# A change to a kernel

A Trainium2 kernel in raw Bass. Each change is traced through the code before it is run; then its result is given, and at the end why.

## The inputs

From the reference program:

~~~python
kernel_name = 'mk_gnn_resnorm_d2_gnn_r8_790b30'
~~~

The reference program's inputs, by name, type and shape:

~~~text
x: float32 [1250, 1024]
src: int32 [20000]
dst: int32 [20000]
L0_gnn_W_self0: float32 [1024, 1024]
L0_gnn_W_neigh0: float32 [1024, 1024]
L0_gnn_b0: float32 [1024]
L0_gnn_W_self1: float32 [1024, 1024]
L0_gnn_W_neigh1: float32 [1024, 1024]
L0_gnn_b1: float32 [1024]
L1_gnn_W: float32 [1024, 1024]
L1_gnn_b: float32 [1024]
~~~

## The kernel

This version passes the check below. Parts that the changes do not touch are left out, as marked.

~~~python
from contextlib import ExitStack
import concourse.bass as bass
from concourse import mybir
P = 128
PSUM_COLS = 512
WINDOW = 48
NO_NODE = 4095
SKIP = 1 << 22
KEY_SHIFT = 2048
EPS = 1e-5
F32 = mybir.dt.float32
F32R = mybir.dt.float32r
I32 = mybir.dt.int32
ACT = mybir.ActivationFunctionType
ALU = mybir.AluOpType
AX_X = mybir.AxisListType.X
def build(nc, x, src, dst, w_self0, w_neigh0, b0, w_self1, w_neigh1, b1, w_gcn, b_gcn, out):
    N, D = x.shape
    E = src.shape[0]
    NT = -(-N // P)
    LAST = N - (NT - 1) * P
    KD = D // P
    NC = D // PSUM_COLS
    EP = 125
    EC = E // EP
    BATCH = EC // NT
    SLOTS = 2
    PAIRS = NT // SLOTS
    BLOCK = NT * P
    CELLS = NT * P * BLOCK
    HALO = EC + 2 * WINDOW
    PAIR_KEYS = BLOCK // EC
    ZEROS = 2 * P
    KEY_LOAD = 1000
    assert E == EP * EC and EC % NT == 0 and NT % SLOTS == 0 and KD % SLOTS == 0
    assert E % KEY_LOAD == 0 and KEY_LOAD % PAIR_KEYS == 0 and KEY_LOAD <= D
    assert BATCH * WINDOW <= BLOCK and N < KEY_SHIFT - 1 and SKIP > CELLS
# ... lines 38 to 43 stand in the diff
            return ctx.enter_context(nc.sbuf_tensor(name, shape, dt))
        def sem(name):
            return ctx.enter_context(nc.semaphore(name))
        def dram(name, shape, dt=F32):
            return nc.dram_tensor(name, shape, dt, kind="Internal").ap()
# ... lines 49 to 54 stand in the diff
        u_hi = sb("u_hi", [P, NT, D], F32R)
        u_lo = sb("u_lo", [P, NT, D], F32R)
        w_hi = sb("w_hi", [P, KD, D], F32R)
        w_lo = sb("w_lo", [P, KD, D], F32R)
        xt_hi = sb("xt_hi", [P, SLOTS, D], F32R)
        xt_lo = sb("xt_lo", [P, SLOTS, D], F32R)
        adj = sb("adj", [P, SLOTS, BLOCK], F32R)
        ones = sb("ones", [P, 2], F32R)
        xin = sb("xin", [P, SLOTS, D], F32)
        raw = sb("raw", [P, SLOTS, D], F32)
        outb = sb("outb", [P, SLOTS, D], F32)
        bias = sb("bias", [P, D], F32)
        zeros = sb("zeros", [P, ZEROS], F32)
        ident = sb("ident", [P, P], F32)
        key = sb("key", [P, HALO], F32)
# ... lines 70 to 75 stand in the diff
        mult_slot = sb("mult_slot", [P, SLOTS, BATCH], F32)
        bad = sb("bad", [P, 4], F32)
        flag = sb("flag", [P, 2], I32)
        dinv = sb("dinv", [P, NT], F32)
        degc = sb("degc", [P, SLOTS], F32)
        dsum = sb("dsum", [P, NT], F32)
        dpart = sb("dpart", [P, SLOTS, NT], F32)
        dsqrt = sb("dsqrt", [P, NT], F32)
        dscale = sb("dscale", [P, NT], F32)
# ... lines 85 to 100 stand in the diff
        edges_in = sem("edges_in")
        halo_set = sem("halo_set")
        ident_zero = sem("ident_zero")
        ident_ready = sem("ident_ready")
        ones_ready = sem("ones_ready")
# ... lines 106 to 111 stand in the diff
        flag_ready = sem("flag_ready")
        keys_out = sem("keys_out")
        keys_in = sem("keys_in")
        keys_used = sem("keys_used")
        pair_eq = sem("pair_eq")
        pair_sum = sem("pair_sum")
        same = sem("same")
        batch_ready = sem("batch_ready")
        batch_copied = sem("batch_copied")
# ... lines 121 to 127 stand in the diff
        xt_turned = sem("xt_turned")
        xt_hi_done = sem("xt_hi_done")
        xt_lo_done = sem("xt_lo_done")
        w_hi_done = sem("w_hi_done")
        w_lo_done = sem("w_lo_done")
        w_used = sem("w_used")
        acc_full = sem("acc_full")
        acc_free = sem("acc_free")
        u_hi_done = sem("u_hi_done")
        u_lo_done = sem("u_lo_done")
        res_done = sem("res_done")
        deg_step = sem("deg_step")
        dsum_zero = sem("dsum_zero")
# ... lines 141 to 159 stand in the diff
        def rows(t):
            return LAST if isinstance(t, int) and t == NT - 1 else P
        def tiles(eng, body):
            with eng.Fori(0, PAIRS - 1) as i:
                for s in range(SLOTS):
# ... lines 165 to 170 stand in the diff
            return buf[:, :, bass.ds(c * P, P)]
        block = ctx.enter_context(nc.Block())
# ... lines 173 to 195 stand in the diff
                    sp.wait_ge(dsum_part, NT)
# ... lines 197 to 261 stand in the diff
                            sp.wait_ge(scattered[s], 16 * EC // SLOTS)
# ... lines 263 to 269 stand in the diff
            for s in range(SLOTS):
                sp.wait_ge(stored[s], 16 * ((STORE[GCN_AGG] + 1) * PAIRS + 1))
        @block.gpsimd
        def _(pool):
            nc.gpsimd.memset(e_dst[0:EP, :], NO_NODE).then_inc(halo_set, 1)
            nc.gpsimd.memset(e_src[0:EP, :], NO_NODE).then_inc(halo_set, 1)
# ... lines 276 to 280 left out
            pool.wait_ge(zeros_ready, 1)
            def clear(table, done):
# ... lines 283 to 289 stand in the diff
                    if scattered_before or not isinstance(i, int):
# ... lines 291 to 297 stand in the diff
                    for j in range(BATCH):
                        pool.indirect_dma_start(
                            table, bass.IndirectOffsetOnAxis(ap=idx_slot[0:EP, s, j:j + 1], axis=0),
                            mult_slot[0:EP, s, j:j + 1], None, bounds_check=CELLS - 1, oob_is_err=False,
                        ).then_inc(scattered[s], 16)
                for s in range(SLOTS):
                    batch(0, s)
# ... lines 305 to 310 stand in the diff
                pool.dma_start(keys_scr.rearrange("(p c) -> p c", c=EC), key[0:EP, WINDOW:WINDOW + EC]).then_inc(keys_out, 16)
                pool.wait_ge(keys_out, 16)
                spread = keys_scr.rearrange("(n k) -> n k", k=KEY_LOAD)
                with pool.Fori(0, E // KEY_LOAD) as n:
# ... lines 315 to 328 stand in the diff
                    act.wait_ge(wt_turned, c + 1)
# ... lines 330 to 344 stand in the diff
                elif q == SELF1:
                    act.wait_ge(res_done, t + 1)
                elif q == MEAN0:
                    act.wait_ge(relu_done, t + 1)
                else:
                    act.wait_ge(norm_done, (0 if q == MEAN1 else NT) + t + 1)
                n = rows(t) if q == GCN_AGG else P
                act.dma_start(results[q][bass.ds(t * P, n), :], outb[0:n, s, :]).then_inc(stored[s], 16)
            def evict(q, t, s):
                if q in (NEIGH0, NEIGH1):
                    act.wait_ge(acc_full, q * NT + t + 1)
                    nc.scalar.activation(row(u_hi, t), acc[:, s, :], ACT.Copy).then_inc(u_hi_done, 1)
                elif q == GCN_LIN:
                    act.wait_ge(acc_free, SLOTS + q * NT + t + 1)
                    nc.scalar.activation(row(u_hi, t), outb[:, s, :], ACT.Copy, scale=dscale[:, bass.ds(t, 1)]
                                         ).then_inc(u_hi_done, 1)
                else:
                    if q in (MEAN1, GCN_AGG):
                        act.wait_ge(mv_done, (0 if q == MEAN1 else NT) + t + 1)
                        nc.scalar.activation(std[:, s:s + 1], mv[:, s, 1:2], ACT.Sqrt, bias=eps[:, 0:1]).then_inc(std_done, 1)
                    store(q, t, s)
# ... lines 366 to 382 stand in the diff
                if q == MEAN0:
                    act.wait_ge(dsum_done, NT)
                    nc.scalar.activation(dsqrt[:, :], dsum[:, :], ACT.Sqrt, bias=1.0).then_inc(dsqrt_done, 1)
        @block.vector
        def _(dve):
            def turn_lo(l, t, s):
                dve.wait_ge(xt_hi_done, l * NT + t + 1)
                nc.vector.tensor_tensor(xt_lo[:, s, :], turned[:, :], xt_hi[:, s, :].bitcast(F32), ALU.subtract
                                        ).then_inc(xt_lo_done, 1)
            def split_lo(l, c, s):
                dve.wait_ge(w_hi_done, l * KD + c + 1)
                if l == LIN[GCN_LIN]:
# ... lines 395 to 401 stand in the diff
                def then_next(ins):
                    steps[0] += 1
                    ins.then_inc(prep, 1)
# ... lines 405 to 418 stand in the diff
                for index, r_hi, r_lo, s_hi, s_lo in ((idx_in, dst_hi, dst_lo, src_hi, src_lo),
                                                      (idx_out, src_hi, src_lo, dst_hi, dst_lo)):
                    at = index[0:EP, :]
                    then_next(nc.vector.scalar_tensor_tensor(at, s_hi, float(P), r_lo, ALU.mult, ALU.add))
                    then_next(nc.vector.scalar_tensor_tensor(at, s_lo, float(BLOCK), at, ALU.mult, ALU.add))
                    then_next(nc.vector.scalar_tensor_tensor(at, r_hi, float(P * BLOCK), at, ALU.mult, ALU.add))
                dve.wait_ge(bad_summed, 1)
# ... lines 426 to 431 stand in the diff
                            c = n * (KEY_LOAD // PAIR_KEYS) + m
                            eq = adj[0:EP, 1, :].rearrange("p (e k) -> p e k", k=PAIR_KEYS)
                            mine = key[0:EP, own].unsqueeze(2).broadcast_to([EP, EC, PAIR_KEYS])
                            all_of = bias[0:EP, bass.ds(m * PAIR_KEYS, PAIR_KEYS)].unsqueeze(1).broadcast_to([EP, EC, PAIR_KEYS])
# ... lines 436 to 448 stand in the diff
                own = key[0:EP, bass.ds(b * BATCH + WINDOW, BATCH)].unsqueeze(2).broadcast_to([EP, BATCH, WINDOW])
                for k, (first, found) in enumerate(((0, before), (WINDOW + 1, behind))):
                    near = windows(key[0:EP, bass.ds(b * BATCH + first, BATCH)])
                    nc.vector.tensor_tensor(eq, own, near, ALU.is_equal).then_inc(same, 1)
                    dve.wait_ge(same, b * STEPS + 2 * k + 1)
                    nc.vector.tensor_reduce(found, eq.bitcast(F32), AX_X, ALU.add).then_inc(same, 1)
                    dve.wait_ge(same, b * STEPS + 2 * k + 2)
                nc.vector.scalar_tensor_tensor(times, before, 1.0, behind, ALU.add, ALU.add).then_inc(same, 1)
                nc.vector.tensor_scalar(skip, before, 0.0, float(SKIP), ALU.is_gt, ALU.mult).then_inc(same, 1)
                dve.wait_ge(same, b * STEPS + 6)
# ... lines 459 to 464 stand in the diff
                return bass.AP(tensor=ap.tensor, offset=ap.offset, ap=[*ap.ap, [1, WINDOW]])
            def degrees(t, s):
                nc.vector.tensor_scalar(degc[:, s:s + 1], count[:, s, 0:1], 1.0, None, ALU.max).then_inc(deg_step, 1)
                dve.wait_ge(deg_step, 2 * t + 1)
                nc.vector.reciprocal(dinv[:, bass.ds(t, 1)], degc[:, s:s + 1]).then_inc(deg_step, 1)
# ... lines 470 to 472 left out
                nc.vector.tensor_tensor(dsum[:, :], dsum[:, :], dpart[:, s, :], ALU.add).then_inc(dsum_done, 1)
                dve.wait_ge(dsum_done, t + 1)
                dve.wait_ge(deg_step, 2 * t + 2)
            def norm(q, t, s):
                n = (0 if q == MEAN1 else NT) + t + 1
                for c in range(NC):
                    nc.vector.bn_stats(stats[:, s, c, :], outb[:, s, c * PSUM_COLS:(c + 1) * PSUM_COLS]).then_inc(stats_done, 1)
# ... lines 480 to 490 stand in the diff
                    dve.wait_ge(u_hi_done, (0 if q == NEIGH0 else NT) + t + 1)
                    nc.vector.tensor_tensor(row(u_lo, t), acc[:, s, :], row(u_hi, t).bitcast(F32), ALU.subtract).then_inc(acc_free, 1)
                    return
                dve.wait_ge(acc_full, q * NT + t + 1)
                if q in STORE:
                    dve.wait_ge(stored[s], 16 * (STORE[q] * PAIRS + pair + 1))
                elif q == GCN_LIN:
                    dve.wait_ge(stored[s], 16 * ((STORE[MEAN1] + 1) * PAIRS + 1))
                if q in biases:
                    dve.wait_ge(bias_full, 16 * (list(biases).index(q) + 1))
# ... lines 501 to 555 stand in the diff
                    if q in AGG and q + 1 in LIN and chunk is not None:
# ... lines 557 to 574 stand in the diff
                ins.then_inc(wt_turned, 1)
# ... lines 576 to 589 stand in the diff
                    for a, right in ((left[0], w_hi), (left[0], w_lo), (left[1], w_hi)):
                        for n in range(NC):
                            cols = slice(n * PSUM_COLS, (n + 1) * PSUM_COLS)
                            ins = nc.tensor.matmul(acc[:, s, cols], a, right[:, k, cols], start=(k == 0 and right is w_hi and a is left[0]),
                                                   stop=(k == KD - 1 and a is left[1]))
                    if k == KD - 1:
                        ins.then_inc(acc_full, 1)
                    elif s == SLOTS - 1:
                        ins.then_inc(w_used, 1)
            def aggregate(q, t, pair, s, chunk, exact):
                def typed(ap):
# ... lines 601 to 611 stand in the diff
                        nc.tensor.matmul(count[:, s, 0:2], a, typed(ones[0:n_k, :]), start=(k == 0), stop=(k == NT - 1))
                    for part in (u_hi, u_lo):
                        for n in range(NC):
                            cols = slice(n * PSUM_COLS, (n + 1) * PSUM_COLS)
                            ins = nc.tensor.matmul(acc[:, s, cols], a, typed(part[0:n_k, k, cols]),
                                                   start=(k == 0 and part is u_hi), stop=(k == NT - 1 and part is u_lo))
                ins.then_inc(acc_full, 1)
# ... lines 619 to 621 left out
            pe.wait_ge(ones_ready, 2)
            turn_tile(NEIGH0, 0, 0, 0)
            pe.wait_ge(bad_ready, 1)
            nc.tensor.matmul(count[0:1, 0, 0:1], bad[0:EP, 0:1], ones_f[0:EP, :], start=True, stop=True).then_inc(bad_summed, 1)
            for q in range(8):
                if q in LIN:
                    tiles(pe, lambda t, pair, s, chunk, q=q: linear(q, t, pair, s))
                    continue
# ... lines 630 to 637 stand in the diff
                    tiles(pe, lambda t, pair, s, chunk, q=q: aggregate(q, t, pair, s, chunk, False))
# ... lines 639 to 656 left out
~~~

## The check

Each version is built for the chip and then run in the instruction-level simulator with its race detector on. The run must end, and the outputs must be finite and agree with the reference within bounds. A version can fail by a data race, a semaphore race, a deadlock, NaN or inf, wrong values, a read of memory that it has not written, or a refusal by the build. The simulator fills memory that was never written with NaN and refuses most reads of bytes that still belong to an earlier tile. The race detector takes semaphore waits and drains, with what follows from them, as order. Queue order serves between TensorE's matmuls and transposes, except in the row-tile case below; on another engine it does not order a compute instruction's write after an earlier compute instruction's read, whatever the distance. It also counts as data races, when nothing orders them, two engines on one PSUM bank and 32-partition quadrant, reads included; two matmuls from different row tiles of one tiling mode into one bank and quadrant; and two Pool instructions in which different Q7 cores both read or both write the same 16 partitions, the cores being counted from each operand's start partition. A wait on an engine's compute instruction covers its earlier compute instructions. Most reads of SBUF or PSUM bytes last written under another tensor's name are refused, padding included.

## Change 1, to the kernel above

~~~diff
--- before.py
+++ after.py
@@ -38,6 +38,8 @@
     NEIGH0, SELF0, MEAN0, NEIGH1, SELF1, MEAN1, GCN_LIN, GCN_AGG = range(8)
     LIN = {NEIGH0: 0, SELF0: 1, NEIGH1: 2, SELF1: 3, GCN_LIN: 4}
     AGG = {MEAN0: 0, MEAN1: 1, GCN_AGG: 2}
+    TURN = {NEIGH0: 0, NEIGH1: 1, GCN_LIN: 2}
+    XIN = {NEIGH0: 0, MEAN0: 1, NEIGH1: 2, SELF1: 3, MEAN1: 4, GCN_LIN: 5, GCN_AGG: 6}
     STORE = {SELF0: 0, MEAN0: 1, SELF1: 2, MEAN1: 3, GCN_AGG: 4}
     with ExitStack() as ctx:
         def sb(name, shape, dt):
@@ -49,6 +51,8 @@
         self_scr = dram("self_scr", [NT * P, D])
         h_scr = dram("h_scr", [NT * P, D])
         y_scr = dram("y_scr", [NT * P, D])
+        xt_hi_scr = dram("xt_hi_scr", [NT * P, D])
+        xt_lo_scr = dram("xt_lo_scr", [NT * P, D])
         keys_scr = dram("keys_scr", [E])
         adj_in = dram("adj_in", [CELLS, 1])
         adj_out = dram("adj_out", [CELLS, 1])
@@ -70,6 +74,8 @@
         idx_in = sb("idx_in", [P, EC], I32)
         idx_out = sb("idx_out", [P, EC], I32)
         mult = sb("mult", [P, EC], F32)
+        loops = sb("loops", [P, EC], F32)
+        ones_nt = sb("ones_nt", [P, NT], F32)
         pairs = sb("pairs", [P, EC], F32)
         repeat = sb("repeat", [P, 4, BATCH], F32)
         idx_slot = sb("idx_slot", [P, SLOTS, BATCH], I32)
@@ -85,16 +91,18 @@
         stats = sb("stats", [P, SLOTS, NC, 6], F32)
         mv = sb("mv", [P, SLOTS, 2], F32)
         std = sb("std", [P, SLOTS], F32)
+        var = sb("var", [P, SLOTS], F32)
         rstd = sb("rstd", [P, SLOTS], F32)
         eps = sb("eps", [P, 1], F32)
         scrap_dve = sb("scrap_dve", [P, 1], F32)
         scrap_pool = sb("scrap_pool", [P, 1], F32)
         ones_f = sb("ones_f", [P, 1], F32)
-        e_dst = outb[:, 0, 0:HALO].bitcast(I32)
-        e_src = outb[:, 0, HALO:2 * HALO].bitcast(I32)
-        part = [outb[:, 1, i * EC:(i + 1) * EC].bitcast(I32) for i in range(4)]
-        sums = [outb[:, 0, 2 * HALO + i * EC:2 * HALO + (i + 1) * EC] for i in range(2)]
-        assert 2 * HALO + 2 * EC <= D and 4 * EC <= D
+        e_dst = bias[:, 0:HALO].bitcast(I32)
+        e_src = bias[:, HALO:2 * HALO].bitcast(I32)
+        e_part = [*(bias[:, 2 * HALO + i * EC:2 * HALO + (i + 1) * EC].bitcast(I32) for i in range(3)), mult[:, :].bitcast(I32)]
+        falls, long = (idx[:, :].bitcast(F32) for idx in (idx_in, idx_out))
+        assert 2 * HALO + 3 * EC <= D
+        raw_slots = [raw[:, 0, :], raw[:, 1, :], outb[:, 0, :], outb[:, 1, :]]
         acc = ctx.enter_context(nc.psum_tensor("acc", [P, SLOTS, D], F32))
         turned = ctx.enter_context(nc.psum_tensor("turned", [P, D], F32))
         count = ctx.enter_context(nc.psum_tensor("count", [P, SLOTS, PSUM_COLS], F32))
@@ -106,6 +114,7 @@
         zeros_ready = sem("zeros_ready")
         cleared_in = sem("cleared_in")
         cleared_out = sem("cleared_out")
+        diagonal_set = sem("diagonal_set")
         prep = sem("prep")
         bad_ready = sem("bad_ready")
         bad_summed = sem("bad_summed")
@@ -121,7 +130,9 @@
         scattered = [sem(f"scattered{s}") for s in range(SLOTS)]
         wt_turned = sem("wt_turned")
         xin_full = [sem(f"xin_full{s}") for s in range(SLOTS)]
-        raw_full = [sem(f"raw_full{s}") for s in range(SLOTS)]
+        raw_full = [sem(f"raw_full{s}") for s in range(2 * SLOTS)]
+        xt_stored = [sem(f"xt_stored{s}") for s in range(SLOTS)]
+        xt_full = [sem(f"xt_full{s}") for s in range(SLOTS)]
         adj_full = [sem(f"adj_full{s}") for s in range(SLOTS)]
         stored = [sem(f"stored{s}") for s in range(SLOTS)]
         bias_full = sem("bias_full")
@@ -141,19 +152,16 @@
         dsum_part = sem("dsum_part")
         dsum_done = sem("dsum_done")
         dsqrt_done = sem("dsqrt_done")
-        dscale_done = sem("dscale_done")
+        dscale_step = sem("dscale_step")
         relu_done = sem("relu_done")
-        loop_added = sem("loop_added")
-        z_done = sem("z_done")
         stats_done = sem("stats_done")
         mv_done = sem("mv_done")
         std_done = sem("std_done")
-        rstd_done = sem("rstd_done")
+        rstd_step = sem("rstd_step")
         norm_done = sem("norm_done")
         eps_ready = sem("eps_ready")
-        sources = {NEIGH0: x, SELF0: x, MEAN0: self_scr, NEIGH1: h_scr, SELF1: h_scr, MEAN1: self_scr,
-                   GCN_LIN: y_scr, GCN_AGG: y_scr}
-        made_by = {MEAN0: SELF0, NEIGH1: MEAN0, SELF1: MEAN0, MEAN1: SELF1, GCN_LIN: MEAN1, GCN_AGG: MEAN1}
+        sources = {NEIGH0: x, MEAN0: self_scr, NEIGH1: h_scr, SELF1: x, MEAN1: self_scr, GCN_LIN: y_scr, GCN_AGG: y_scr}
+        made_by = {MEAN0: SELF0, NEIGH1: MEAN0, MEAN1: SELF1, GCN_LIN: MEAN1, GCN_AGG: MEAN1}
         results = {SELF0: self_scr, MEAN0: h_scr, SELF1: self_scr, MEAN1: y_scr, GCN_AGG: out}
         weights = [w_neigh0, w_self0, w_neigh1, w_self1, w_gcn]
         biases = {SELF0: b0, SELF1: b1, GCN_LIN: b_gcn}
@@ -165,6 +173,15 @@
                     body(i * SLOTS + s, i, s, i * SLOTS + s)
             for s in range(SLOTS):
                 body(NT - SLOTS + s, PAIRS - 1, s, None)
+        def raw_slot(l, c):
+            return c % (2 * SLOTS) if l in (LIN[NEIGH0], LIN[SELF0], LIN[SELF1]) else c % SLOTS
+        def raw_count(l, c):
+            before = sum(raw_slot(m, d) == raw_slot(l, c) for m in range(l) for d in range(KD))
+            return before + sum(raw_slot(l, d) == raw_slot(l, c) for d in range(c + 1))
+        def raw_wait(l, c, s):
+            if isinstance(c, int):
+                return 16 * raw_count(l, c)
+            return 16 * raw_count(l, s) + 8 * (c - s)
         def row(buf, t):
             return buf[:, bass.ds(t, 1), :].rearrange("p a d -> p (a d)")
         def turned_part(buf, c):
@@ -173,23 +190,41 @@
         @block.sync
         def _(sp):
             def load_weights(l, c, s):
-                if l == LIN[GCN_LIN] and isinstance(c, int) and c < SLOTS:
-                    sp.wait_ge(res_done, NT - SLOTS + s + 1)
-                elif l > 0 or c >= SLOTS:
+                if not isinstance(c, int):
                     sp.wait_ge(w_lo_done, l * KD + c - SLOTS + 1)
-                sp.dma_start(raw[:, s, :], weights[l][bass.ds(c * P, P), :]).then_inc(raw_full[s], 16)
+                elif raw_slot(l, c) >= SLOTS and c < 2 * SLOTS:
+                    if l == LIN[SELF0]:
+                        sp.wait_ge(w_lo_done, LIN[SELF0] * KD)
+                    elif l == LIN[SELF1]:
+                        sp.wait_ge(stored[s % SLOTS], 16 * ((STORE[MEAN0] + 1) * PAIRS + 1))
+                elif raw_count(l, c) > 1:
+                    chunks = [m * KD + d for m in range(l + 1) for d in range(KD)
+                              if m * KD + d < l * KD + c and raw_slot(m, d) == raw_slot(l, c)]
+                    sp.wait_ge(w_lo_done, chunks[-1] + 1)
+                slot = s if not isinstance(c, int) else raw_slot(l, c)
+                sp.dma_start(raw_slots[slot], weights[l][bass.ds(c * P, P), :]).then_inc(raw_full[slot], 16)
             def load_tile(q, t, pair, s):
-                before, t_before = (q, t - SLOTS) if not isinstance(t, int) or t >= SLOTS else (q - 1, NT - SLOTS + s)
-                if before == GCN_AGG:
-                    sp.wait_ge(z_done, t_before + 1)
-                elif before in LIN:
-                    sp.wait_ge(xt_turned, LIN[before] * NT + t_before + 1)
+                before, t_before = q, t - SLOTS
+                if isinstance(t, int) and t < SLOTS:
+                    before = next((p for p in XIN if XIN[p] == XIN[q] - 1), None)
+                    t_before = NT - SLOTS + s
+                if before in TURN:
+                    sp.wait_ge(xt_turned, TURN[before] * NT + t_before + 1)
+                elif before == SELF1:
+                    sp.wait_ge(res_done, t_before + 1)
                 elif before in AGG:
                     sp.wait_ge(acc_free, SLOTS + before * NT + t_before + 1)
                 if q in made_by:
                     sp.wait_ge(stored[s], 16 * (STORE[made_by[q]] * PAIRS + pair + 2))
                 n = rows(t) if sources[q] is x else P
                 sp.dma_start(xin[0:n, s, :], sources[q][bass.ds(t * P, n), :]).then_inc(xin_full[s], 16)
+            def load_turned(q, t, s):
+                sp.wait_ge(acc_full, q * NT + t - SLOTS + 1)
+                if isinstance(t, int) and t < SLOTS:
+                    for b in range(SLOTS):
+                        sp.wait_ge(xt_stored[b], 16 + 32 * (TURN[q - 1] + 1) * PAIRS)
+                for scr, buf in ((xt_hi_scr, xt_hi), (xt_lo_scr, xt_lo)):
+                    sp.dma_start(buf[:, s, :].bitcast(F32), scr[bass.ds(t * P, P), :]).then_inc(xt_full[s], 16)
             def load_adj(q, t, s):
                 if isinstance(t, int) and t < SLOTS and q != MEAN0:
                     sp.wait_ge(acc_full, ({MEAN1: MEAN0, GCN_AGG: MEAN1}[q] + 1) * NT)
@@ -197,65 +232,48 @@
                 table = (adj_out if q == GCN_AGG else adj_in).rearrange("(a p b) o -> a p (b o)", p=P, b=BLOCK)
                 sp.dma_start(adj[:, s, :].bitcast(F32), table[bass.ds(t, 1), :, :].rearrange("a p b -> (a p) b")
                              ).then_inc(adj_full[s], 16)
-            def load_residual(t, s):
-                if isinstance(t, int) and t < SLOTS:
-                    sp.wait_ge(w_lo_done, (LIN[SELF1] + 1) * KD)
-                else:
-                    sp.wait_ge(res_done, t - SLOTS + 1)
-                n = rows(t)
-                sp.dma_start(raw[0:n, s, :], x[bass.ds(t * P, n), :]).then_inc(raw_full[s], 16)
             def load_bias(q):
                 if q == SELF0:
                     sp.wait_ge(flag_ready, 2)
                 else:
                     sp.wait_ge(acc_free, SLOTS + ({SELF1: SELF0, GCN_LIN: SELF1}[q] + 1) * NT)
                 sp.dma_start(bias[:, :], biases[q].rearrange("(a d) -> a d", a=1).broadcast_to([P, D])).then_inc(bias_full, 16)
-            def first_tiles(q):
-                for s in range(SLOTS):
-                    load_tile(q, s, 0, s)
-                    if q in AGG:
-                        load_adj(q, s, s)
-                        if q + 1 in LIN:
-                            load_weights(LIN[q + 1], s, s)
-                    if q == SELF1:
-                        load_residual(s, s)
+            def tile(q, t, pair, s):
+                if q in XIN:
+                    load_tile(q, t, pair, s)
+                if q in (SELF0, SELF1):
+                    load_turned(q, t, s)
+                if q in AGG:
+                    load_adj(q, t, s)
+                    if q + 1 in LIN and not (isinstance(t, int) and t >= KD):
+                        load_weights(LIN[q + 1], t, s)
             def other_tiles(q):
-                def body(t, pair, s):
-                    load_tile(q, t, pair, s)
-                    if q in AGG:
-                        load_adj(q, t, s)
-                        if q + 1 in LIN and not isinstance(t, int):
-                            load_weights(LIN[q + 1], t, s)
-                    if q == SELF1:
-                        load_residual(t, s)
                 with sp.Fori(1, PAIRS - 1) as i:
                     for s in range(SLOTS):
-                        body(i * SLOTS + s, i, s)
+                        tile(q, i * SLOTS + s, i, s)
                 for s in range(SLOTS):
-                    body(NT - SLOTS + s, PAIRS - 1, s)
+                    tile(q, NT - SLOTS + s, PAIRS - 1, s)
+            load_tile(NEIGH0, 0, 0, 0)
+            for c in range(2 * SLOTS):
+                load_weights(0, c, c)
             sp.wait_ge(halo_set, 2)
             for ids, where in ((dst, e_dst), (src, e_src)):
                 grid = ids.rearrange("(p c) -> p c", c=EC)
                 sp.dma_start(where[0:EP, WINDOW:WINDOW + EC], grid).then_inc(edges_in, 16)
                 sp.dma_start(where[1:EP, 0:WINDOW], grid[0:EP - 1, EC - WINDOW:EC]).then_inc(edges_in, 16)
                 sp.dma_start(where[0:EP - 1, WINDOW + EC:HALO], grid[1:EP, 0:WINDOW]).then_inc(edges_in, 16)
-            load_tile(NEIGH0, 0, 0, 0)
-            for c in range(KD):
-                load_weights(0, c, c % SLOTS)
-                if c == 1:
-                    load_tile(NEIGH0, 1, 0, 1)
+            for c in range(2 * SLOTS, KD):
+                load_weights(0, c, c)
+            load_tile(NEIGH0, 1, 0, 1)
             other_tiles(NEIGH0)
             for q in range(1, 8):
                 if q in LIN and q - 1 in LIN:
-                    for c in range(SLOTS):
+                    for c in range(2 * SLOTS):
                         load_weights(LIN[q], c, c)
-                    for s in range(SLOTS):
-                        load_tile(q, s, 0, s)
-                    for c in range(SLOTS, KD):
-                        load_weights(LIN[q], c, c % SLOTS)
-                    if q == SELF1:
-                        for s in range(SLOTS):
-                            load_residual(s, s)
+                    tile(q, 0, 0, 0)
+                    for c in range(2 * SLOTS, KD):
+                        load_weights(LIN[q], c, c)
+                    tile(q, 1, 0, 1)
                 else:
                     if q == MEAN0:
                         for s in range(SLOTS):
@@ -263,7 +281,8 @@
                     if q == GCN_AGG:
                         for s in range(SLOTS):
                             sp.wait_ge(scattered[s], 16 * EC)
-                    first_tiles(q)
+                    for s in range(SLOTS):
+                        tile(q, s, 0, s)
                 if q in biases:
                     load_bias(q)
                 other_tiles(q)
@@ -283,7 +302,7 @@
                 blocks = table.rearrange("(a p b) o -> a p (b o)", p=P, b=BLOCK)
                 for a in range(NT):
                     pool.dma_start(blocks[a].rearrange("p (c z) -> p c z", z=ZEROS), zeros[:, :].unsqueeze(1).broadcast_to([P, BLOCK // ZEROS, ZEROS])).then_inc(done, 16)
-            def scatter(table, cleared, index, scattered_before):
+            def scatter(table, cleared, index, counts, scattered_before):
                 def batch(i, s):
                     b = i * SLOTS + s
                     pool.wait_ge(batch_ready, b + 1)
@@ -291,7 +310,7 @@
                         pool.wait_ge(scattered[s], (i + scattered_before * PAIRS) * (16 * BATCH))
                     cols = bass.ds(b * BATCH, BATCH)
                     nc.gpsimd.tensor_copy(idx_slot[0:EP, s, :], index[0:EP, cols]).then_inc(batch_copied, 1)
-                    nc.gpsimd.tensor_copy(mult_slot[0:EP, s, :], mult[0:EP, cols]).then_inc(batch_copied, 1)
+                    nc.gpsimd.tensor_copy(mult_slot[0:EP, s, :], counts[0:EP, cols]).then_inc(batch_copied, 1)
                     pool.wait_ge(cleared, 16 * NT)
                     pool.wait_ge(batch_copied, (b + 1 + scattered_before * NT) * 2)
                     nc.gpsimd.tensor_tensor(scrap_pool[0:EP, :], mult_slot[0:EP, s, 0:1], mult_slot[0:EP, s, 0:1], ALU.add)
@@ -305,6 +324,9 @@
                 with pool.Fori(1, PAIRS) as i:
                     for s in range(SLOTS):
                         batch(i, s)
+            pool.wait_ge(ones_ready, 3)
+            pool.wait_ge(raw_full[raw_slot(0, KD - 1)], raw_wait(0, KD - 1, 0))
+            clear(adj_in, cleared_in)
             pool.wait_ge(flag_ready, 1)
             general = pool.value_load(flag[0:1, 0:1], min_val=0, max_val=1)
             with pool.If(general > 0):
@@ -315,14 +337,21 @@
                     pool.wait_ge(keys_used, n * (KEY_LOAD // PAIR_KEYS) + 1)
                     pool.dma_start(bias[0:EP, 0:KEY_LOAD], spread[bass.ds(n, 1), :].broadcast_to([EP, KEY_LOAD])
                                    ).then_inc(keys_in, 16)
-            clear(adj_in, cleared_in)
-            scatter(adj_in, cleared_in, idx_in, 0)
+            scatter(adj_in, cleared_in, idx_in, mult, 0)
             clear(adj_out, cleared_out)
-            scatter(adj_out, cleared_out, idx_out, 1)
+            pool.wait_ge(cleared_out, 16 * NT)
+            diagonal = bass.AP(tensor=adj_out.tensor, offset=0, ap=[[BLOCK + 1, P], [P * BLOCK + P, NT], [1, 1]])
+            pool.dma_start(diagonal, ones_nt[:, :].unsqueeze(2)).then_inc(diagonal_set, 16)
+            pool.wait_ge(diagonal_set, 16)
+            scatter(adj_out, cleared_out, idx_out, loops, 1)
         @block.scalar
         def _(act):
             def turn_hi(l, t, s):
                 act.wait_ge(xt_turned, l * NT + t + 1)
+                if l < TURN[GCN_LIN]:
+                    act.wait_ge(xt_stored[s], 16 + 32 * l * PAIRS + 16 * (t - s))
+                else:
+                    act.wait_ge(xt_stored[s], 16 + 32 * TURN[GCN_LIN] * PAIRS)
                 nc.scalar.activation(xt_hi[:, s, :], turned[:, :], ACT.Copy).then_inc(xt_hi_done, 1)
             def split_hi(l, c, s):
                 if l == LIN[GCN_LIN]:
@@ -330,15 +359,19 @@
                     nc.scalar.activation(turned_part(w_hi, c), turned[:, :].rearrange("p (k o) -> p k o", k=KD), ACT.Copy
                                          ).then_inc(w_hi_done, 1)
                     return
-                act.wait_ge(raw_full[s], 16 * ((l * KD + c) // SLOTS + 1) if isinstance(c, int)
-                            else 8 * (l * KD + c - s) + 16)
+                slot = raw_slot(l, c) if isinstance(c, int) else s
+                act.wait_ge(raw_full[slot], raw_wait(l, c, s))
                 if l == LIN[NEIGH1]:
                     act.wait_ge(acc_full, (SELF0 + 1) * NT)
                 elif l > 0 and c < KD - 1:
                     act.wait_ge(w_used, (l * PAIRS - 1) * (KD - 1) + c + 1)
                 elif l > 0:
                     act.wait_ge(acc_full, {LIN[SELF0]: SELF0, LIN[SELF1]: SELF1}[l] * NT)
-                nc.scalar.activation(row(w_hi, c), raw[:, s, :], ACT.Copy).then_inc(w_hi_done, 1)
+                nc.scalar.activation(row(w_hi, c), raw_slots[slot], ACT.Copy).then_inc(w_hi_done, 1)
+            def store_turned(l, t, s):
+                act.wait_ge(xt_lo_done, l * NT + t + 1)
+                for scr, buf in ((xt_hi_scr, xt_hi), (xt_lo_scr, xt_lo)):
+                    act.dma_start(scr[bass.ds(t * P, P), :], buf[:, s, :].bitcast(F32)).then_inc(xt_stored[s], 16)
             def store(q, t, s):
                 if q == SELF0:
                     act.wait_ge(acc_free, SLOTS + q * NT + t + 1)
@@ -366,17 +399,23 @@
             act.wait_ge(eps_ready, 1)
             turn_hi(0, 0, 0)
             for c in range(KD):
-                split_hi(0, c, c % SLOTS)
+                split_hi(0, c, c)
+            store_turned(0, 0, 0)
             for q in range(8):
                 def body(t, pair, s, chunk, q=q):
-                    if q in LIN and not (isinstance(t, int) and t == NT - 1):
-                        turn_hi(LIN[q], t + 1, 1 - s)
-                    elif isinstance(t, int) and t == NT - 1 and q + 1 in LIN:
-                        turn_hi(LIN[q + 1], 0, 0)
-                        if q in LIN:
-                            for c in range(KD):
-                                split_hi(LIN[q + 1], c, c % SLOTS)
+                    last = isinstance(t, int) and t == NT - 1
+                    if q in TURN and not last:
+                        turn_hi(TURN[q], t + 1, 1 - s)
+                    elif last and q + 1 in TURN:
+                        turn_hi(TURN[q + 1], 0, 0)
+                    elif last and q + 1 in LIN:
+                        for c in range(KD):
+                            split_hi(LIN[q + 1], c, c)
                     evict(q, t, s)
+                    if q in (NEIGH0, NEIGH1) and not last:
+                        store_turned(TURN[q], t + 1, 1 - s)
+                    elif last and q + 1 == NEIGH1:
+                        store_turned(TURN[q + 1], 0, 0)
                     if q in AGG and q + 1 in LIN and chunk is not None:
                         split_hi(LIN[q + 1], chunk, s)
                 tiles(act, body)
@@ -395,7 +434,8 @@
                     nc.vector.tensor_tensor(turned_part(w_lo, c), turned[:, :].rearrange("p (k o) -> p k o", k=KD),
                                             turned_part(w_hi, c).bitcast(F32), ALU.subtract).then_inc(w_lo_done, 1)
                 else:
-                    nc.vector.tensor_tensor(row(w_lo, c), raw[:, s, :], row(w_hi, c).bitcast(F32), ALU.subtract
+                    slot = raw_slot(l, c) if isinstance(c, int) else s
+                    nc.vector.tensor_tensor(row(w_lo, c), raw_slots[slot], row(w_hi, c).bitcast(F32), ALU.subtract
                                             ).then_inc(w_lo_done, 1)
             def edge_list():
                 steps = [0]
@@ -405,14 +445,15 @@
                     dve.wait_ge(prep, steps[0])
                 dve.wait_ge(edges_in, 16 * 6)
                 own = slice(WINDOW, WINDOW + EC)
-                dst_hi, dst_lo, src_hi, src_lo = (p[0:EP, :] for p in part)
+                dst_hi, dst_lo, src_hi, src_lo = (p[0:EP, :] for p in e_part)
                 nc.vector.scalar_tensor_tensor(key[0:EP, :], e_dst[0:EP, :], float(KEY_SHIFT), e_src[0:EP, :],
                                                ALU.mult, ALU.add)
-                falls, long = (v[0:EP, :] for v in sums)
-                nc.vector.tensor_tensor(falls, e_dst[0:EP, WINDOW + 1:WINDOW + 1 + EC], e_dst[0:EP, own], ALU.is_lt)
-                then_next(nc.vector.tensor_tensor(long, e_dst[0:EP, 2 * WINDOW:2 * WINDOW + EC], e_dst[0:EP, own], ALU.is_le))
-                then_next(nc.vector.tensor_tensor(falls, falls, long, ALU.add))
-                nc.vector.tensor_reduce(bad[0:EP, 0:1], falls, AX_X, ALU.add).then_inc(bad_ready, 1)
+                nc.vector.tensor_tensor(falls[0:EP, :], e_dst[0:EP, WINDOW + 1:WINDOW + 1 + EC], e_dst[0:EP, own], ALU.is_lt)
+                then_next(nc.vector.tensor_tensor(long[0:EP, :], e_dst[0:EP, 2 * WINDOW:2 * WINDOW + EC], e_dst[0:EP, own], ALU.is_le))
+                then_next(nc.vector.tensor_tensor(falls[0:EP, :], falls[0:EP, :], long[0:EP, :], ALU.add))
+                nc.vector.tensor_tensor(loops[0:EP, :], e_dst[0:EP, own], e_src[0:EP, own], ALU.is_equal)
+                then_next(nc.vector.tensor_reduce(bad[0:EP, 0:1], falls[0:EP, :], AX_X, ALU.add))
+                nc.vector.memset(bad[0:EP, 2:3], 0.0).then_inc(bad_ready, 1)
                 for ids, hi, lo in ((e_dst, dst_hi, dst_lo), (e_src, src_hi, src_lo)):
                     nc.vector.tensor_scalar(hi, ids[0:EP, own], 7, None, ALU.logical_shift_right)
                     then_next(nc.vector.tensor_scalar(lo, ids[0:EP, own], P - 1, None, ALU.bitwise_and))
@@ -426,6 +467,7 @@
                 nc.vector.tensor_scalar(flag[0:1, 0:1], count[0:1, 0, 0:1], 0.0, None, ALU.is_gt).then_inc(flag_ready, 1)
                 dve.wait_ge(flag_ready, 1)
                 general = dve.value_load(flag[0:1, 0:1], min_val=0, max_val=1)
+                found = outb[0:EP, 0, 0:EC]
                 with dve.If(general > 0):
                     with dve.Fori(0, E // KEY_LOAD) as n:
                         with dve.Fori(0, KEY_LOAD // PAIR_KEYS) as m:
@@ -436,13 +478,13 @@
                             dve.wait_ge(keys_in, (n + 1) * 16)
                             nc.vector.tensor_tensor(eq, mine, all_of, ALU.is_equal).then_inc(keys_used, 1)
                             dve.wait_ge(keys_used, c + 2)
-                            nc.vector.tensor_reduce(sums[0][0:EP, :], eq.bitcast(F32), AX_X, ALU.add).then_inc(pair_eq, 1)
+                            nc.vector.tensor_reduce(found, eq.bitcast(F32), AX_X, ALU.add).then_inc(pair_eq, 1)
                             dve.wait_ge(pair_eq, c + 1)
-                            nc.vector.tensor_tensor(pairs[0:EP, :], pairs[0:EP, :], sums[0][0:EP, :], ALU.add).then_inc(pair_sum, 1)
+                            nc.vector.tensor_tensor(pairs[0:EP, :], pairs[0:EP, :], found, ALU.add).then_inc(pair_sum, 1)
                             dve.wait_ge(pair_sum, c + 1)
                 nc.vector.memset(bad[0:EP, 1:2], 0.0).then_inc(flag_ready, 1)
             def repeats(b):
-                STEPS = 8
+                STEPS = 9
                 cols = bass.ds(b * BATCH, BATCH)
                 before, behind, times, skip = (repeat[0:EP, k, :] for k in range(4))
                 eq = adj[0:EP, 1, 0:BATCH * WINDOW].rearrange("p (c w) -> p c w", w=WINDOW)
@@ -459,6 +501,8 @@
                 nc.vector.tensor_tensor(mult[0:EP, cols], times, pairs[0:EP, cols], ALU.max).then_inc(same, 1)
                 nc.vector.tensor_tensor(idx_out[0:EP, cols], idx_out[0:EP, cols], skip, ALU.add).then_inc(same, 1)
                 dve.wait_ge(same, b * STEPS + 8)
+                nc.vector.tensor_tensor(loops[0:EP, cols], loops[0:EP, cols], mult[0:EP, cols], ALU.add).then_inc(same, 1)
+                dve.wait_ge(same, b * STEPS + 9)
                 nc.vector.tensor_tensor(idx_in[0:EP, cols], idx_in[0:EP, cols], skip, ALU.add).then_inc(batch_ready, 1)
                 dve.wait_ge(batch_ready, b + 1)
             def windows(ap):
@@ -480,11 +524,23 @@
                 dve.wait_ge(stats_done, n * NC)
                 nc.vector.memset(scrap_dve[:, :], 0.0)
                 nc.vector.bn_aggr(mv[:, s, :], stats[:, s, :, :]).then_inc(mv_done, 1)
+                dve.wait_ge(mv_done, n)
+                nc.vector.tensor_scalar(var[:, s:s + 1], mv[:, s, 1:2], EPS, None, ALU.add).then_inc(rstd_step, 1)
                 dve.wait_ge(std_done, n)
-                nc.vector.reciprocal(rstd[:, s:s + 1], std[:, s:s + 1]).then_inc(rstd_done, 1)
-                dve.wait_ge(rstd_done, n)
+                nc.vector.reciprocal(rstd[:, s:s + 1], std[:, s:s + 1]).then_inc(rstd_step, 1)
+                newton(rstd[:, s:s + 1], var[:, s:s + 1], std[:, s:s + 1], rstd_step, n * 6 - 4)
                 nc.vector.tensor_scalar(outb[:, s, :], outb[:, s, :], mv[:, s, 0:1], rstd[:, s:s + 1], ALU.subtract, ALU.mult
                                         ).then_inc(norm_done, 1)
+            def newton(root, value, spare, step, done):
+                dve.wait_ge(step, done)
+                nc.vector.tensor_tensor(spare, root, root, ALU.mult).then_inc(step, 1)
+                dve.wait_ge(step, done + 1)
+                nc.vector.tensor_tensor(spare, spare, value, ALU.mult).then_inc(step, 1)
+                dve.wait_ge(step, done + 2)
+                nc.vector.tensor_scalar(spare, spare, -0.5, 1.5, ALU.mult, ALU.add).then_inc(step, 1)
+                dve.wait_ge(step, done + 3)
+                nc.vector.tensor_tensor(root, root, spare, ALU.mult).then_inc(step, 1)
+                dve.wait_ge(step, done + 4)
             def evict(q, t, pair, s):
                 z = outb[:, s, :]
                 if q in (NEIGH0, NEIGH1):
@@ -501,55 +557,50 @@
                     nc.vector.tensor_tensor(z, acc[:, s, :], bias[:, :], ALU.add).then_inc(acc_free, 1)
                 if q == SELF1:
                     dve.wait_ge(acc_free, SLOTS + q * NT + t + 1)
-                    dve.wait_ge(raw_full[s], 16 * ((LIN[SELF1] + 1) * KD // SLOTS + pair + 1))
-                    nc.vector.tensor_tensor(z, z, raw[:, s, :], ALU.add).then_inc(res_done, 1)
+                    dve.wait_ge(xin_full[s], 16 * (XIN[q] * PAIRS + pair + 1))
+                    nc.vector.tensor_tensor(z, z, xin[:, s, :], ALU.add).then_inc(res_done, 1)
                 elif q == GCN_LIN:
                     dve.wait_ge(u_hi_done, 2 * NT + t + 1)
                     nc.vector.scalar_tensor_tensor(row(u_lo, t), z, dscale[:, bass.ds(t, 1)], row(u_hi, t).bitcast(F32),
                                                    ALU.mult, ALU.subtract).then_inc(u_lo_done, 1)
-                elif q in (MEAN0, MEAN1):
+                elif q in AGG:
                     if q == MEAN0:
                         degrees(t, s)
-                    dve.wait_ge(xin_full[s], 16 * (q * PAIRS + pair + 1))
-                    nc.vector.scalar_tensor_tensor(z, acc[:, s, :], dinv[:, bass.ds(t, 1)], xin[:, s, :], ALU.mult, ALU.add
+                    scale = dscale if q == GCN_AGG else dinv
+                    dve.wait_ge(xin_full[s], 16 * (XIN[q] * PAIRS + pair + 1))
+                    nc.vector.scalar_tensor_tensor(z, acc[:, s, :], scale[:, bass.ds(t, 1)], xin[:, s, :], ALU.mult, ALU.add
                                                    ).then_inc(acc_free, 1)
                     dve.wait_ge(acc_free, SLOTS + q * NT + t + 1)
                     if q == MEAN0:
                         nc.vector.tensor_scalar(z, z, 0.0, None, ALU.max).then_inc(relu_done, 1)
                     else:
                         norm(q, t, s)
-                elif q == GCN_AGG:
-                    nc.vector.tensor_tensor(z, acc[:, s, :], row(u_hi, t).bitcast(F32), ALU.add).then_inc(acc_free, 1)
-                    dve.wait_ge(acc_free, SLOTS + q * NT + t + 1)
-                    nc.vector.tensor_tensor(z, z, row(u_lo, t).bitcast(F32), ALU.add).then_inc(loop_added, 1)
-                    dve.wait_ge(loop_added, t + 1)
-                    dve.wait_ge(xin_full[s], 16 * (q * PAIRS + pair + 1))
-                    nc.vector.scalar_tensor_tensor(z, z, dscale[:, bass.ds(t, 1)], xin[:, s, :], ALU.mult, ALU.add).then_inc(z_done, 1)
-                    dve.wait_ge(z_done, t + 1)
-                    norm(q, t, s)
             nc.vector.memset(eps[:, :], EPS).then_inc(eps_ready, 1)
             nc.vector.memset(ones[:, :].bitcast(F32), 1.0).then_inc(ones_ready, 1)
             nc.vector.memset(ones_f[:, :], 1.0).then_inc(ones_ready, 1)
+            nc.vector.memset(ones_nt[:, :], 1.0).then_inc(ones_ready, 1)
             nc.vector.memset(dsum[:, :], 0.0).then_inc(dsum_zero, 1)
             nc.vector.memset(pairs[:, :], 0.0).then_inc(keys_used, 1)
             for s in range(SLOTS):
                 nc.vector.memset(degc[:, s:s + 1], 0.0).then_inc(acc_free, 1)
                 nc.vector.memset(std[:, s:s + 1], 0.0).then_inc(stored[s], 16)
+                nc.vector.memset(rstd[:, s:s + 1], 0.0).then_inc(xt_stored[s], 16)
             dve.wait_ge(dsum_zero, 1)
             dve.wait_ge(keys_used, 1)
             turn_lo(0, 0, 0)
             for c in range(KD):
-                split_lo(0, c, c % SLOTS)
+                split_lo(0, c, c)
             edge_list()
             for q in range(8):
                 def body(t, pair, s, chunk, q=q):
-                    if q in LIN and not (isinstance(t, int) and t == NT - 1):
-                        turn_lo(LIN[q], t + 1, 1 - s)
-                    elif isinstance(t, int) and t == NT - 1 and q + 1 in LIN:
-                        turn_lo(LIN[q + 1], 0, 0)
-                        if q in LIN:
-                            for c in range(KD):
-                                split_lo(LIN[q + 1], c, c % SLOTS)
+                    last = isinstance(t, int) and t == NT - 1
+                    if q in TURN and not last:
+                        turn_lo(TURN[q], t + 1, 1 - s)
+                    elif last and q + 1 in TURN:
+                        turn_lo(TURN[q + 1], 0, 0)
+                    elif last and q + 1 in LIN:
+                        for c in range(KD):
+                            split_lo(LIN[q + 1], c, c)
                     if q == NEIGH0:
                         repeats(t)
                     evict(q, t, pair, s)
@@ -557,18 +608,19 @@
                         split_lo(LIN[q + 1], chunk, s)
                 tiles(dve, body)
                 if q == MEAN0:
+                    nc.vector.tensor_scalar(dsum[:, :], dsum[:, :], 1.0, None, ALU.add).then_inc(dscale_step, 1)
                     dve.wait_ge(dsqrt_done, 1)
-                    nc.vector.reciprocal(dscale[:, :], dsqrt[:, :]).then_inc(dscale_done, 1)
-                    dve.wait_ge(dscale_done, 1)
+                    nc.vector.reciprocal(dscale[:, :], dsqrt[:, :]).then_inc(dscale_step, 1)
+                    newton(dscale[:, :], dsum[:, :], dsqrt[:, :], dscale_step, 2)
         @block.tensor
         def _(pe):
             def turn_tile(q, t, pair, s):
-                pe.wait_ge(xin_full[s], 16 * (q * PAIRS + pair + 1))
+                pe.wait_ge(xin_full[s], 16 * (XIN[q] * PAIRS + pair + 1))
                 for k in range(KD):
                     ins = nc.tensor.transpose(turned[:, k * P:(k + 1) * P], xin[:, s, k * P:(k + 1) * P], ident[:, :])
                 ins.then_inc(xt_turned, 1)
             def turn_weights(c, s):
-                pe.wait_ge(raw_full[s], 8 * (LIN[GCN_LIN] * KD + c - s) + 16 * (PAIRS + 1))
+                pe.wait_ge(raw_full[s], raw_wait(LIN[GCN_LIN], c, s))
                 pe.wait_ge(w_lo_done, LIN[GCN_LIN] * KD + c)
                 for k in range(KD):
                     ins = nc.tensor.transpose(turned[:, k * P:(k + 1) * P], raw[:, s, k * P:(k + 1) * P], ident[:, :])
@@ -576,14 +628,14 @@
             def linear(q, t, pair, s):
                 l = LIN[q]
                 last = isinstance(t, int) and t == NT - 1
-                pe.wait_ge(xt_lo_done, l * NT + t + 1)
+                if q in TURN:
+                    pe.wait_ge(xt_lo_done, TURN[q] * NT + t + 1)
+                else:
+                    pe.wait_ge(xt_full[s], 32 * ((0 if q == SELF0 else PAIRS) + pair + 1))
                 pe.wait_ge(acc_free, q * NT + t + 1)
                 for k in range(KD):
-                    if k == KD // 2:
-                        if not last:
-                            turn_tile(q, t + 1, pair + s, 1 - s)
-                        elif q + 1 in LIN:
-                            turn_tile(q + 1, 0, 0, 0)
+                    if k == KD // 2 and q in TURN and not last:
+                        turn_tile(q, t + 1, pair + s, 1 - s)
                     if s == 0:
                         pe.wait_ge(w_lo_done, l * KD + (k + 1 if l != LIN[GCN_LIN] else KD))
                     left = [part[:, s, k * P:(k + 1) * P] for part in (xt_hi, xt_lo)]
@@ -601,11 +653,13 @@
                     return ap.bitcast(F32) if exact else ap
                 pe.wait_ge(acc_free, q * NT + t + 1)
                 pe.wait_ge(adj_full[s], 16 * (AGG[q] * PAIRS + pair + 1))
-                if isinstance(t, int) and t == NT - 1 and q + 1 in LIN:
-                    if q == MEAN1:
-                        pe.wait_ge(w_lo_done, (LIN[GCN_LIN] + 1) * KD)
-                    turn_tile(q + 1, 0, 0, 0)
                 for k in range(NT):
+                    if k == NT // 2 and isinstance(t, int) and t == NT - 1 and q + 1 in LIN:
+                        if q == MEAN1:
+                            pe.wait_ge(w_lo_done, (LIN[GCN_LIN] + 1) * KD)
+                        turn_tile(q + 1, 0, 0, 0)
+                    if q == GCN_AGG and s == 0:
+                        pe.wait_ge(u_lo_done, k + 1)
                     n_k = rows(k)
                     a = typed(adj[0:n_k, s, k * P:(k + 1) * P])
                     if q == MEAN0:
@@ -630,8 +684,6 @@
                 if q == MEAN0:
                     pe.wait_ge(flag_ready, 2)
                     general = pe.value_load(flag[0:1, 0:1], min_val=0, max_val=1)
-                if q == GCN_AGG:
-                    pe.wait_ge(u_lo_done, NT)
                 with pe.If(general > 0):
                     tiles(pe, lambda t, pair, s, chunk, q=q: aggregate(q, t, pair, s, chunk, True))
                 with pe.Else():
~~~

### Trace

1. Hunks in order.
 - Names: `TURN`, `XIN`; DRAM `xt_hi_scr`, `xt_lo_scr`; SBUF `loops`, `ones_nt`, `var`.
 - Edge scratch moves from `outb` to `bias`, `mult`, `idx_in`, `idx_out`; `raw_slots` adds both halves of `outb`.
 - Semaphores: `diagonal_set`, `xt_stored`, `xt_full`, `dscale_step`, `rstd_step`, four `raw_full`.
 - SP: new raw slot order, `load_turned`, residual through `xin`.
 - Pool: earlier clear of `adj_in`, a diagonal of ones in `adj_out`, `loops` as its counts.
 - ACT: `store_turned`, new waits.
 - DVE: `loops`, `STEPS = 9`, `newton`, shorter GCN_AGG, `dsum` plus 1.
 - PE: transposes for three phases only, moved in `aggregate`, `u_lo_done` per k.

2. Sizes. `acc`, `turned` and `count` in eight banks give D = 1024, KD = 8, NC = 2. Eight chunks are split inside `Fori(0, PAIRS - 1)`, so NT = 10, PAIRS = 5, BLOCK = 1280. The asserts on EC leave 120 or 160. At 160, `2 * HALO + 3 * EC` is 512 + 480 = 992, within 1024.

3. SBUF bytes at EC = 160: u 81920, w 65536, xt 16384, adj 10240, xin/raw/outb 24576, bias 4096, zeros/ident/key 2560, the five EC-wide buffers 3200, and about 1000 for the small ones. The sum is near 209500, under about 208 KiB, the usable size the Trainium skill gives on its SBUF page. Space closes.

4. Raw slots. Layer 0 fills slots 0 to 3 with no wait, and c = 4 waits `w_lo_done` 1. Layer 1, c = 2 waits 8. Can that DMA meet `found` in `outb`? SP first issues `load_tile(NEIGH0, 9)`, waiting `xt_turned` 8; PE turned tile 7 inside linear(6), after `acc_free` 7, hence after DVE's evict(4), which follows `edge_list`. Ordered. Layer 3, c = 2 waits `stored[0]` 176 = 16 + 80 + 80, the last MEAN0 store. SELF0's first DVE write to `outb` follows `acc_full`, which follows all 16 `w_lo_done`.

5. `raw_wait(2, c, s)`: slot 0 has count 4 before, so 80 + 8*(c - s): c = 0 gives 80, c = 6 gives 128. Each chunk adds 16 to its slot, so it matches. The last AGG tiles, 8 and 9, load no weights, as `t >= KD`.

6. Turned tiles. `xt_stored[s]` starts at 16 from a memset. `turn_hi(0, 2, 0)` waits 16 + 32, the two stores of tile 0; the last trip, t = 8, waits 144; layer 1 starts at 176. `load_turned(SELF0, 0)` waits `acc_full` 9 and both `xt_stored` 176: tile 8's matmuls and all stores are done. PE waits `xt_full` 32, both DMAs, and the next load of that slot follows that tile's `acc_full`, so no two tiles mix on the count. SELF1 uses 336 and 32*(5 + pair + 1). NEIGH1's overwrite of the scratch follows PE's SELF0 waits through `xt_turned`. Closes.

7. `xin`. MEAN0 tile 0 waits `xt_turned` 9; SELF1 tile 0 waits 19; MEAN1 tile 0 waits `res_done` 9; GCN_AGG tile 0 waits `xt_turned` 29. Readers wait 16*(XIN*5 + pair + 1). All agree with the loads.

8. Edge list. `falls` and `long` live in `idx_in` and `idx_out`; the reduce is waited through `prep` before the indices are written. `src_lo` in `mult` is last read before `flag_ready`. The key loads into `bias` follow `flag_ready` 1. `repeats`: four in the loop, two, two, then `loops` is the ninth, and `same` 9 is waited before `batch_ready`. Closes.

9. Diagonal. The cell of p in tile t is t*P*BLOCK + p*BLOCK + t*P + p; the access pattern steps BLOCK + 1 and P*BLOCK + P. Its greatest offset is 9*163968 + 127*1281 = 1638399, the last cell of 1638400. `ones_nt` is behind `ones_ready` 3, and the scatter follows `diagonal_set` 16. Self-loop edges carry count plus one. Right.

10. Deadlock at MEAN1's last tile: PE at k = 5 waits `w_lo_done` 40, then `xin_full` for GCN_LIN tile 0. That load waits `acc_free` 61, which is evict(8), before DVE's `turn_lo(2, 0, 0)`. No cycle. In GCN_AGG tile 0, each k waits `u_lo_done` k + 1, and slot 1 follows in PE order.

11. `norm`. Each call adds six to `rstd_step`; after var and reciprocal of call n the value is 6n - 4, which `newton` waits for. ACT rewrites `std[s]` only after a later `mv_done`, which covers DVE's earlier work. Closes.

12. `dscale` after MEAN0. New on DVE: `nc.vector.tensor_scalar(dsum[:, :], dsum[:, :], 1.0, None, ALU.add).then_inc(dscale_step, 1)`, and only after it `dve.wait_ge(dsqrt_done, 1)`. ACT, unchanged: `act.wait_ge(dsum_done, NT)` then `nc.scalar.activation(dsqrt[:, :], dsum[:, :], ACT.Sqrt, bias=1.0).then_inc(dsqrt_done, 1)`. Does anything put ACT's read of `dsum` before DVE's write?

13. DVE at tile 9: `dsum_done` reaches 10 in `degrees`, then the scale-and-add, then the relu with `relu_done` 10, then the new add at once. No wait on ACT's square root stands between. ACT at tile 9: `store` waits `relu_done` 10, `store_turned` waits `xt_lo_done` 11 (raised early in DVE's tile 9), then the activation. ACT waits on nothing later than the relu, and `dscale_step` is waited only by DVE. So neither order is enforced: ACT reads 40 bytes per partition that DVE may be writing. The overview page of the Trainium skill says engines run in parallel and synchronise only through semaphores. If the add wins, ACT takes the root of degree + 2 instead of degree + 1.

14. The remainder of this chain: `newton` on `dscale` waits step 2, after add and reciprocal, and its counts fit. `dsqrt` as spare is written after ACT finished it. Only the `dsum` pair is open.

15. Weighing. The slot reuse, scratch round trip, counts and diagonal close. The write of `dsum` by DVE against the read by ACT is unordered on every schedule and needs no particular input, so the race detector meets it at the end of MEAN0. Wrong scales would be a later and only possible result, which Newton's step would partly repair. Forecast: a data race on `dsum`.

Verdict before the run: it fails with a data race (chance of passing: 4 in 100).

### Result

The version was refused by the build.

~~~text
ValueError: Your last dimension for adj_out ap.ap=[[1281, 128], [163968, 10]] isn't contiguous! This results in O(n) DMAs for 1 element each. Fix or silence with `dma_start(..., allow_slow_non_contiguous=True)` or `with nc.allow_non_contiguous_dma(reason=...)`, which add [1, 1] padding
  line 706, in kernel: build(nc, *args)
  line 291, in build: @block.gpsimd
  line 344, in _: pool.dma_start(diagonal, ones_nt[:, :].unsqueeze(2)).then_inc(diagonal_set, 16)
~~~

## Trying a fix

The build refuses the Pool DMA into `adj_out`. Its destination pattern prints as [[1281, 128], [163968, 10]]: 1281 is `BLOCK + 1`, 163968 is `P * BLOCK + P`, and the [1, 1] of `diagonal` is gone, so each of 1280 elements stands alone. The change brought in this line; step 9 checked its offsets and its waits. A repair must write the ones in contiguous runs, not silence the message. `adj_out` is already cleared, so copying `ident` onto each diagonal block gives the same table in runs of 128. PE's transposes use `ident` before `bad_summed`, and Pool follows through `flag_ready`, so the source is ready. No other printed DMA of the change has such a pattern. The refusal also hid steps 12 and 13: the `dsum` add must follow `dsqrt_done`.

~~~diff
--- before.py
+++ after.py
@@ -341,6 +341,6 @@
             clear(adj_out, cleared_out)
             pool.wait_ge(cleared_out, 16 * NT)
-            diagonal = bass.AP(tensor=adj_out.tensor, offset=0, ap=[[BLOCK + 1, P], [P * BLOCK + P, NT], [1, 1]])
-            pool.dma_start(diagonal, ones_nt[:, :].unsqueeze(2)).then_inc(diagonal_set, 16)
+            diagonal = bass.AP(tensor=adj_out.tensor, offset=0, ap=[[BLOCK, P], [P * BLOCK + P, NT], [1, P]])
+            pool.dma_start(diagonal, ident[:, :].unsqueeze(1).broadcast_to([P, NT, P])).then_inc(diagonal_set, 16)
             pool.wait_ge(diagonal_set, 16)
             scatter(adj_out, cleared_out, idx_out, loops, 1)
@@ -609,6 +609,6 @@
                 tiles(dve, body)
                 if q == MEAN0:
+                    dve.wait_ge(dsqrt_done, 1)
                     nc.vector.tensor_scalar(dsum[:, :], dsum[:, :], 1.0, None, ALU.add).then_inc(dscale_step, 1)
-                    dve.wait_ge(dsqrt_done, 1)
                     nc.vector.reciprocal(dscale[:, :], dsqrt[:, :]).then_inc(dscale_step, 1)
                     newton(dscale[:, :], dsum[:, :], dsqrt[:, :], dscale_step, 2)
~~~

The last dimension is now 128 contiguous floats, and the greatest offset stays 1638399. The zeros of `ident` fall on cells cleared before and not yet scattered. `diagonal_set` still rises by 16, and no SBUF is added. The add now follows ACT's read of `dsum`; `dscale_step` still reaches 2 before `newton`. The risk left is a further fault in the large rewrite that the refused build never ran, likely a race around reused buffers. Chance of passing: 77 in 100.

The patched version passed the check.

The run confirms that the build takes the new pattern and that the outputs agree with the reference; the patched version was not run on a chip. The patch cures the refusal. `ones_nt` and Pool's `ones_ready` 3 wait now serve nothing. The `dsum` hunk was not tested alone. "A repair must write the ones in contiguous runs" is stricter than the rule, since the message also offers an opt-in. "so the source is ready" rests partly on left-out lines: PE's wait for `ident` is not printed.

## Why change 1 failed

In this raw Bass kernel the builder refuses a plain DMA whose last dimension is not contiguous, unless the call, or a `with nc.allow_non_contiguous_dma(...)` around it, opts in. That rule comes from the message; the DMA page of the Trainium skill says that a strided last dimension lowers to one descriptor per element. Before the change no diagonal was written: GCN_AGG's eviction added `row(u_hi, t)` and `row(u_lo, t)` itself, so no such transfer existed.

A separate fault lies in `dsum`: a write on one engine after a read on another needs a wait, and nothing put ACT's square root before DVE's add. The order of `dsqrt_done` before the add supplies it. No run showed that race.

On a chip. The build refuses this version, so no program exists and nothing reaches a chip.

The trace in hindsight. Step 9 went wrong. It checked the offsets and the semaphores and ended "Right." without asking whether the builder takes single elements far apart. The printed pattern shows that every element stands alone, and the `dma_start` call passes no opt-in. The code printed before the run does not show that a trailing `[1, 1]` is dropped. Step 15 wrongly counts the diagonal among the parts that close, and then forecast the race, although a refusal by the build comes before any run.

Steps 12 and 13 describe a real second fault, which the patched version also orders. Step 15's "the race detector meets it" was not run.

To carry over. When a change adds a DMA over a strided pattern, such as a matrix diagonal, check whether its last dimension is contiguous and, if not, whether the call or a `with` around it opts in, besides offsets and waits. A trailing `[1, 1]` did not count as a contiguous dimension here.
